# A change to a kernel

A Trainium2 kernel in raw Bass. Each change is traced through the code before it is run; then its result is given, and at the end why.

## The inputs

From the reference program:

~~~python
kernel_name = 'mk_gps_d1_gnn_r8_3ffd64'
~~~

The reference program's inputs, by name, type and shape:

~~~text
x: float32 [6250, 256]
src: int32 [106250]
dst: int32 [106250]
edge_weight: float32 [106250]
L0_gnn_weight: float32 [256, 256]
L0_mix_Wqkv: float32 [1536, 256]
L0_mix_Wout: float32 [256, 512]
L0_mix_bout: float32 [256]
L0_ffn_gate_w: float32 [256, 16]
L0_ffn_gate_b: float32 [16]
L0_ffn_w1: float32 [16, 256, 512]
L0_ffn_b1: float32 [16, 512]
L0_ffn_w2: float32 [16, 512, 256]
L0_ffn_b2: float32 [16, 256]
L0_ffn_gamma: float32 [256]
L0_ffn_beta: float32 [256]
~~~

## The kernel

This version passes the check below. Parts that the changes do not touch are left out, as marked.

~~~python
from contextlib import ExitStack
import concourse.bass as bass
from concourse import mybir
F32 = mybir.dt.float32
I32 = mybir.dt.int32
U32 = mybir.dt.uint32
ALU = mybir.AluOpType
ACT = mybir.ActivationFunctionType
AX = mybir.AxisListType
P = 128
N = 6250
D = 256
KD = D // P
CH = 7
NC = 7
NT = NC * CH
# ... lines 17 to 23 left out
GT = 3
WIN = 4
W = P // WIN
BT = GT * WIN
TILES = -(-EDGES // P)
NB = -(-TILES // BT)
NG = NB * WIN
ET = NB * BT
GW = 448
NW = NP // GW
ACT_ROWS = 5
E, F = 16, 512
FC = F // P
TS = 128
# ... lines 38 to 44 stand in the diff
NPOS = [(2 * n + E * (TS - 1)) // TS for n in ROWS_OF]
SURE = [-(-2 * n // TS) for n in ROWS_OF]
POS0 = [sum(NPOS[:p]) for p in range(NPART + 1)]
NPOSITIONS = POS0[NPART]
PART = [max(p for p in range(NPART) if PT[p] <= q) for q in range(NT)]
# ... lines 50 to 61 stand in the diff
def complete(q):
# ... lines 63 to 98 stand in the diff
        if not tiles or ready[tiles[0][0]] > b:
# ... lines 100 to 152 stand in the diff
GATES_BEFORE = [sum(b - a for o, (a, b) in enumerate(GROUPS) if _AT["gate", o] < _AT["mix", g]) for g in range(len(GROUPS))]
MIXES_BEFORE = [sum(b - a for o, (a, b) in enumerate(GROUPS) if _AT["mix", o] < _AT["gate", g]) for g in range(len(GROUPS))]
FIN_AT = {q: n for n, q in enumerate(q for f in FINS for q in range(*FIN[f]))}
assert MIXES == GATES == list(range(len(GROUPS)))
assert [w[1:] for w in ORDER if w[0] == "moe"] == [(p, j) for p in range(NPART) for j in range(NPOS[p])]
assert sorted(FIN_AT) == list(range(NT)) and FINS == [w[1] for w in ORDER if w[0] == "fin2"]
assert [w[1] for s in POOL_AFTER for w in s if w[0] == "pick"] == FINS
assert [w[1] for s in POOL_AFTER for w in s if w[0] == "scatter"] == list(range(NPART))
TURNS = [("kv", q) for q in range(NT)]
for _w in ORDER:
    if _w[0] in ("mix", "gate"):
        TURNS += [(_w[0], q) for q in range(*GROUPS[_w[1]])]
    if _w[0] == "rank":
# ... lines 166 to 172 stand in the diff
    return sum(g % 2 == s for g in range(POS0[p + 1]))
def rows_loaded(s, p):
    return sum(g % XB == s for g in range(POS0[p + 1]))
def gps_layer(nc, x, src, dst, first_dst, edge_w, gnn_w, wkv, wq, wout, bout, gate_w, gate_b,
# ... lines 177 to 179 left out
    ys = [nc.dram_tensor(f"results_by_slot{i}", (NPOS[i] * TS + (2 * P if i == NPART - 1 else 0), D), F32, kind="Internal").ap() for i in range(NPART)]
    with ExitStack() as ctx:
        def sb(name, shape, dt=F32):
            return ctx.enter_context(nc.sbuf_tensor(name, shape, dt))
        def sem(name):
            return ctx.enter_context(nc.semaphore(name))
        def sems(name, n):
            return [sem(f"{name}{i}") for i in range(n)]
        X2 = sb("X2", [P, NT, D])
        aggT = sb("aggT", [P, KD, NP])
# ... lines 190 to 196 stand in the diff
        KV_ROOM = KD * 2 * INNER + 2 * NJ * D + NJ * P + 3 * 2 * INNER
        MOE_ROOM = WB * (W1ROW + W2BROW) + 2 * (FC * TS + KD * TS) + XB * D
        room = sb("room", [P, max(KV_ROOM, MOE_ROOM)])
        def carve(space):
            at = [0]
            def take(*shape):
# ... lines 203 to 205 left out
                at[0] += n
                assert at[0] <= space.shape[1]
                piece = space[:, at[0] - n:at[0]]
# ... lines 209 to 217 left out
        ks = [take(INNER) for _ in range(2)]
        vs = [take(INNER) for _ in range(2)]
        take = carve(room[:, :])
        w1_sb = [take(W1ROW) for _ in range(WB)]
        w2_sb = [take(W2BROW) for _ in range(WB)]
        hT = [take(FC, TS) for _ in range(2)]
        xg = [take(D) for _ in range(XB)]
        xgT = [take(KD, TS) for _ in range(2)]
        R = E * MOST
        desk = sb("desk", [P, 6 * R + 2 * D + max(NPOS) * E])
        take = carve(desk[:, :])
# ... lines 229 to 234 stand in the diff
        relp = sb("relp", [P, NB])
        base_i = sb("base_i", [P, NB], I32)
        ident = sb("ident", [P, P])
        iota = sb("iota", [P, P])
# ... lines 239 to 241 left out
        bout_b = sb("bout_b", [P, D])
        gamma_b = sb("gamma_b", [P, D])
        beta_b = sb("beta_b", [P, D])
        gb_b = sb("gb_b", [P, E])
        logits = sb("logits", [P, MG, E])
        top8 = sb("top8", [P, MG, 8])
        top8_i = sb("top8_i", [P, MG, 8], U32)
        top = sb("top", [P, 2, NT])
# ... lines 250 to 255 stand in the diff
        f_r = sb("f_r", [P, FG])
        kv_var = [sb(f"kv_var{i}", [P, 2 * HEADS]) for i in range(2)]
        kv_r = sb("kv_r", [P, 2 * HEADS])
        kv_s = sb("kv_s", [P, HEADS])
        eps_t = sb("eps_t", [P, 1])
        slot_f = sb("slot_f", [P, 2, NT])
# ... lines 262 to 276 stand in the diff
        base_w = flat[:, NG:2 * NG]
        lowest = flat[:, 2 * NG:2 * NG + NB]
        base_b = flat[:, 2 * NG + NB:2 * NG + 2 * NB]
        ahead_w = flat[:, 2 * NG + 2 * NB:3 * NG + 2 * NB]
        gen_room = ring[:, GT:, :].rearrange("p a d -> p (a d)")
        iota_gen = gen_room[:, 0:GW]
        Sgen = gen_room[:, GW:(1 + GT) * GW].rearrange("p (t w) -> p t w", t=GT)
        ps = ctx.enter_context(nc.psum_tensor("ps", [P, 8, 512], F32))
        acc = [ps[:, i, 0:D] for i in range(2)]
        placed = [ps[:, i, D:2 * D] for i in range(2)]
        tps = ps[:, 2, 0:D]
        rps = [ps[:, 2, i * E * MOST:(i + 1) * E * MOST] for i in range(2)]
        dotps = ps[:, 3, :].rearrange("p (j e) -> p j e", j=NJ)
        wide = [ps[:, 4 + 2 * i:6 + 2 * i, :].rearrange("p a b -> p (a b)") for i in range(2)]
        lps = [ps[:, 3 + i, 0:D] for i in range(2)]
# ... lines 292 to 300 left out
        x_in = sems("x_in", NC + 1)
# ... lines 302 to 311 left out
        gen_gathered = sems("gen_gathered", GT)
# ... lines 313 to 316 left out
        gathered = sems("gathered", 2)
        compared = sem("compared")
        selected = sem("selected")
        batch_done = sem("batch_done")
        acc_copied = sem("acc_copied")
        pm_ready = sem("pm_ready")
        placed_done = sem("placed_done")
        agg_added = sem("agg_added")
        turned = sem("turned")
# ... lines 326 to 333 left out
        k_scaled = sem("k_scaled")
        dots_done = sem("dots_done")
        bd_done = sem("bd_done")
        t1_done = sem("t1_done")
# ... lines 338 to 344 stand in the diff
        y_bn = sem("y_bn")
        y_stats = sem("y_stats")
        y_std = sem("y_std")
        y_recip = sem("y_recip")
# ... lines 349 to 356 left out
        zero_out = sem("zero_out")
        scattered = sem("scattered")
        w_done = sem("w_done")
        xg_in = sems("xg_in", XB)
        xg_turned = sem("xg_turned")
        xg_copied = sem("xg_copied")
        w1_in = sems("w1_in", WB)
        w2_in = sems("w2_in", WB)
        l1_done = sem("l1_done")
        relu_done = sem("relu_done")
# ... lines 367 to 373 stand in the diff
        f_stats = sem("f_stats")
        f_std = sem("f_std")
# ... lines 376 to 382 stand in the diff
        def after_turn_used(eng, n):
            m = n - 2
            while m >= 0 and TURNS[m][0] == "rank":
                m -= 2
            if m >= 0:
                kind, q = TURNS[m]
                if kind == "kv":
                    eng.wait_ge(kv_done, q + 1)
                elif kind == "mix":
                    eng.wait_ge(mixed, MIX_AT[q] + 1)
                else:
                    eng.wait_ge(gated, GATE_AT[q] + 1)
        def where_taken(eng, p, j, work, done):
            g = POS0[p] + j
# ... lines 397 to 404 stand in the diff
                eng.sem_inc(done, 1)
        def run(stages, slot):
            for stage in SLOTS[slot]:
                if stage[0] in stages:
                    stages[stage[0]](*stage[1:])
        TABLES = [(dstrel[:, :].bitcast(I32), dst), (first_i, first_dst.to_broadcast([P, NG]))]
        CONSTS = [(ew[:, :], edge_w), (src_sb[:, :], src), (wkv_sb, wkv)]
        LATER = [(wq_sb, wq), (wout_sb, wout), (gnn_sb[:, :, :], gnn_w), (gate_sb[:, :, :], gate_w),
                 (bout_b[:, :], bout.to_broadcast([P, D])), (gamma_b[:, :], gamma.to_broadcast([P, D])),
                 (beta_b[:, :], beta.to_broadcast([P, D])), (gb_b[:, :], gate_b.to_broadcast([P, E]))]
# ... lines 415 to 418 left out
        def _(sp):
            sp.dma_start(X2[:, 0:2, :], rows_of(x, 0, 2)).then_inc(x_in[0], 16)
            sp.dma_start(X2[:, 2:CH, :], rows_of(x, 2, CH - 2)).then_inc(x_in[NC], 16)
            for o, i in TABLES:
                sp.dma_start(o, i).then_inc(tables_in, 16)
            for c in range(1, NC):
                sp.dma_start(X2[:, c * CH:(c + 1) * CH, :], rows_of(x, c * CH, CH)).then_inc(x_in[c], 16)
            for o, i in CONSTS:
                sp.dma_start(o, i).then_inc(consts_in, 16)
            for c in range(NC):
                sp.wait_ge(normed, ACT_ROWS * (c + 1))
                sp.wait_ge(dve_normed, c + 1)
                sp.dma_start(rows_of(table, c * CH, CH), X2[:, c * CH:(c + 1) * CH, :]).then_inc(table_out, 16)
# ... lines 432 to 466 left out
            def moe(p, j):
                if j == 0:
                    sp.wait_ge(slots_done, p + 1)
                    load_weights(p, 0)
                    sp.wait_ge(scattered, 32 * PT[p + 1])
# ... lines 472 to 476 left out
                load_weights(p, j + 2)
            def store(f):
                for i, q in enumerate(range(*FIN[f])):
                    sp.wait_ge(f_done, FIN_AT[q] + 1)
# ... lines 481 to 493 stand in the diff
            pool.memset(ones[:], 1.0).then_inc(pool_consts, 1)
            pool.memset(eps_t[:], EPS).then_inc(pool_consts, 1)
            pool.memset(aggT[:, :, :], 0.0).then_inc(pool_consts, 1)
            pool.memset(bd, 0.0).then_inc(pool_consts, 1)
# ... lines 498 to 507 left out
            ends = [b for b in range(1, NB) if begun(b) != begun(b - 1)] + [NB]
            for b0, b1 in zip([0] + ends, ends):
                low = pool.memset(lowest[:, b0:b1], float(begun(b0) * P))
# ... lines 511 to 514 left out
            with pool.If(bad > 0):
                with pool.Fori(0, NG) as g:
                    pool.wait_ge(gen_idx_in, 16 * (g + 1))
                    pool.sem_inc(pool_past)
                    for t in range(GT):
                        pool.indirect_dma_start(
                            out=ring[:, t, :], out_offset=None, in_=table,
# ... lines 522 to 524 left out
            def scatter(p):
                pool.wait_ge(slots_done, p + 1)
                pool.wait_ge(y_normed, GATE_AT[PT[p + 1] - 1] + 1)
                if p == 0:
                    pool.wait_ge(zero_out, 16 * 3)
# ... lines 530 to 532 left out
                for q in range(PT[p], PT[p + 1]):
                    for k in range(2):
                        pool.indirect_dma_start(
                            out=xs[p % 2], out_offset=bass.IndirectOffsetOnAxis(ap=slot_i[:, k, q:q + 1], axis=0),
                            in_=X2[:, q, :], in_offset=None).then_inc(scattered, 16)
            def pick(f):
                p, i = PART[FIN[f][0]], fin_buffer(f)
# ... lines 540 to 546 stand in the diff
                            out=pk[i][k][:, n, :], out_offset=None, in_=ys[p],
                            in_offset=bass.IndirectOffsetOnAxis(ap=slot_i[:, k, q:q + 1], axis=0),
                        ).then_inc(picked[i], 16)
            pool.wait_ge(consts_in, 16 * len(CONSTS))
            for b in range(NB):
                after(pool, batch_done, b - 1)
                for m in range(min(BT, TILES - b * BT)):
                    pool.indirect_dma_start(
                        out=ring[:, b % 2 * BT + m, :], out_offset=None, in_=table,
                        in_offset=bass.IndirectOffsetOnAxis(ap=src_sb[:, b * BT + m:b * BT + m + 1], axis=0),
                    ).then_inc(gathered[b % 2], 16)
                for stage in POOL_AFTER[b]:
                    {"scatter": scatter, "pick": pick}[stage[0]](stage[1])
            for stage in POOL_AFTER[NB]:
                {"scatter": scatter, "pick": pick}[stage[0]](stage[1])
        @block.scalar
        def _(act):
# ... lines 564 to 570 stand in the diff
                    act.activation(X2[:, q, :], X2[:, q, :], ACT.Identity, bias=nmr[:, q:q + 1],
                                   scale=rstd[:, q:q + 1]).then_inc(normed, 1)
            act.wait_ge(pool_consts, 11)
            def copy_turned(kind, q):
                n = TURN_AT[kind, q]
                act.wait_ge(turned, n + 1)
                after_turn_used(act, n)
                act.copy(tT[n % 2][:, :], tps).then_inc(turn_copied, 1)
            def zero_rows(t, rows):
                act.dma_start(t.rearrange("(p a) d -> p a d", p=P),
                              zeros.unsqueeze(1).to_broadcast([P, rows // P, D])).then_inc(zero_out, 16)
            def root(q):
                act.wait_ge(kv_var_done, q + 1)
                act.activation(kv_var[q % 2][:, :], kv_var[q % 2][:, :], ACT.Sqrt, bias=eps_t[:],
                               scale=1.0 / DH).then_inc(kv_std_done, 1)
            def kv(q):
                if q == 0:
                    copy_turned("kv", 0)
                if q + 1 < NT:
                    copy_turned("kv", q + 1)
# ... lines 591 to 593 left out
                after(act, kv_var_done, q)
                act.activation(sq, wide[q % 2], ACT.Square).then_inc(kv_squared, 1)
                after(act, dots_done, q - 1)
                act.copy(vs[q % 2], wide[q % 2][:, INNER:]).then_inc(v_copied, 1)
                if q in (2, 6):
                    zero_rows(xs[q // 4][:, :], XROWS[q // 4])
                if q == 10:
                    zero_rows(ys[NPART - 1][DUMMY:, :], 2 * P)
            def mid(_):
                root(NT - 1)
                act.wait_ge(t1_done, 1)
                act.copy(T1, wide[0].rearrange("p (j d) -> p j d", j=NJ)).then_inc(t1_copied, 1)
                act.wait_ge(m_done, 1)
                act.copy(M[:, :, :], wide[1][:, 0:KD * D].rearrange("p (k d) -> p k d", k=KD)).then_inc(m_copied, 1)
# ... lines 608 to 614 stand in the diff
                act.activation(rstd[:, a:b], mv[:, a:b, 1], ACT.Sqrt, bias=eps_t[:]).then_inc(y_std, 1)
                act.wait_ge(y_rstd, g + 1)
                def row(q):
                    act.wait_ge(w_done, GATE_AT[q] + 1)
                    act.activation(X2[:, q, :], X2[:, q, :], ACT.Identity, bias=nmr[:, q:q + 1],
                                   scale=rstd[:, q:q + 1]).then_inc(y_normed, 1)
                row(a)
                for q in range(a, b):
                    if q + 1 < b:
                        row(q + 1)
                    copy_turned("gate", q)
            def rank(p):
                nt = PT[p + 1] - PT[p]
                act.wait_ge(exp_in, p + 1)
                p1 = prob[:, 1, PT[p]:PT[p + 1]]
                act.activation(p1, p1, ACT.Exp).then_inc(exp_done, 1)
                act.wait_ge(turned, TURN_AT["rank", p] + 1)
                act.copy(before_me[:, 0:E * nt], rps[0][:, 0:E * nt])
                act.copy(tot[:, 0:E * nt], rps[1][:, 0:E * nt]).then_inc(turn_copied, 1)
            def xg_copy(g):
                act.wait_ge(xg_turned, g + 1)
                after(act, l1_done, g - 1)
                act.copy(xgT[g % 2], xgps.rearrange("p (k t) -> p k t", k=KD)).then_inc(xg_copied, 1)
# ... lines 638 to 641 left out
            def moe(p, j):
# ... lines 643 to 646 left out
                if j + 1 < NPOS[p]:
                    xg_copy(g + 1)
                def relu():
                    act.wait_ge(l1_done, g + 1)
                    after(act, l2_done, g - 1)
# ... lines 652 to 658 left out
                if j + 1 == NPOS[p]:
                    store_y(p, j)
            def fin2(f):
                n = FIN[f][1] - FIN[f][0]
                act.wait_ge(f_stats, FINS.index(f) + 1)
                act.activation(f_r[:, 0:n], f_mv[:, 0:n, 1], ACT.Sqrt, bias=eps_t[:]).then_inc(f_std, 1)
# ... lines 665 to 672 stand in the diff
            def stats_chunk(c):
                for j in range(CH):
                    if j == 0:
                        dve.wait_ge(x_in[c], 16)
                    if c == 0 and j == 2:
                        dve.wait_ge(x_in[NC], 16)
                    dve.bn_stats(bn[:, j, :], X2[:, c * CH + j, :])
                dve.drain()
                for j in range(CH):
                    dve.bn_aggr(mv[:, c * CH + j, :], bn[:, j, :])
                dve.drain().then_inc(stats_done, 1)
# ... lines 684 to 690 stand in the diff
                dve.drain().then_inc(rstd_done, 1)
                for q in range(c * CH + ACT_ROWS, (c + 1) * CH):
                    ins = dve.tensor_scalar(X2[:, q, :], X2[:, q, :], rstd[:, q:q + 1], nmr[:, q:q + 1],
                                            ALU.mult, ALU.add)
# ... lines 695 to 703 left out
            dve.tensor_copy(dstrel[:, :], dstrel[:, :].bitcast(I32))
            dve.drain()
            w3 = base_w.rearrange("p (b w) -> p b w", w=WIN)
            dve.tensor_tensor(w3, w3, lowest.unsqueeze(2).to_broadcast([P, NB, WIN]), ALU.max)
            dve.drain()
            dve.tensor_scalar(base_b, w3[:, :, 0], float(NP - P), None, ALU.min)
# ... lines 710 to 768 left out
            def select(b):
                cols = slice(b * BT, (b + 1) * BT)
                after(dve, batch_done, b - 1)
                dve.tensor_tensor(S[b % 2][:, :, :], iota[:, 0:W].unsqueeze(1).to_broadcast([P, BT, W]),
                                  dstrel[:, cols].unsqueeze(2).to_broadcast([P, BT, W]), ALU.is_equal).then_inc(compared, 1)
                after(dve, placed_done, b - 1)
                dve.tensor_scalar(Pm[b % 2][:, :], iota[:, :], relp[:, b:b + 1], None, ALU.is_equal).then_inc(pm_ready, 1)
                dve.wait_ge(compared, b + 1)
                dve.tensor_tensor(S[b % 2][:, :, :], S[b % 2][:, :, :],
                                  ew[:, cols].unsqueeze(2).to_broadcast([P, BT, W]), ALU.mult).then_inc(selected, 1)
            def add(b):
                start = dve.value_load(base_i[0:1, b:b + 1], min_val=0, max_val=NP - P)
                dve.wait_ge(placed_done, b + 1)
                after(dve, agg_added, b)
                win = aggT[:, :, bass.ds(start, P)]
                dve.tensor_tensor(win, win, placed[b % 2].rearrange("p (k n) -> p k n", k=KD), ALU.add).then_inc(agg_added, 1)
            def scale_k(q):
                dve.wait_ge(kv_std_done, q + 1)
                dve.reciprocal(kv_r[:, :], kv_var[q % 2][:, :]).then_inc(kv_r_done, 1)
                dve.wait_ge(kv_r_done, q + 1)
                dve.tensor_tensor(kv_s[:, :], kv_r[:, 0:HEADS], kv_r[:, HEADS:], ALU.mult).then_inc(kv_s_done, 1)
                dve.wait_ge(kv_s_done, q + 1)
                after(dve, dots_done, q - 1)
                dve.tensor_tensor(ks[q % 2].rearrange("p (h d) -> p h d", d=DH),
                                  wide[q % 2][:, 0:INNER].rearrange("p (h d) -> p h d", d=DH),
                                  kv_s[:, :].unsqueeze(2).to_broadcast([P, HEADS, DH]), ALU.mult).then_inc(k_scaled, 1)
            def kv(q):
# ... lines 796 to 798 left out
                dve.tensor_reduce(kv_var[q % 2][:, :], sq.rearrange("p (h d) -> p h d", d=DH), AX.X,
                                  ALU.add).then_inc(kv_var_done, 1)
            def mid(_):
                scale_k(NT - 1)
                dve.wait_ge(dots_done, NT)
                for a in range(2):
                    half = slice(a * DH, (a + 1) * DH)
                    dve.tensor_scalar(bd[half, :, half], dotps[half, :, half], 1.0 / N, None, ALU.mult).then_inc(bd_done, 1)
                dve.wait_ge(later_in, 16 * len(LATER))
# ... lines 808 to 815 stand in the diff
                def last(q):
                    dve.tensor_tensor(last_add[q], X2[:, q, :].rearrange("p (k n) -> p k n", k=KD),
                                      beta_b[:, :].rearrange("p (k n) -> p k n", k=KD), ALU.add).then_inc(w_done, 1)
                biased(a)
                for q in range(a, b):
                    if q + 1 < b:
# ... lines 822 to 828 stand in the diff
                dve.wait_ge(y_bn, MIX_AT[b - 1] + 1)
                for q in range(a, b):
                    agg = dve.bn_aggr(mv[:, q, :], bn[:, q - a, :])
                agg.then_inc(y_stats, 1)
                for q in range(a, b):
                    last(q)
            def gate(g):
                a, b = GROUPS[g]
                dve.wait_ge(y_std, g + 1)
                dve.reciprocal(rstd[:, a:b], rstd[:, a:b]).then_inc(y_recip, 1)
                dve.wait_ge(y_recip, g + 1)
                dve.scalar_tensor_tensor(out=nmr[:, a:b], in0=mv[:, a:b, 0], scalar=-1.0, in1=rstd[:, a:b],
                                         op0=ALU.mult, op1=ALU.mult).then_inc(y_rstd, 1)
                for q in range(a, b):
                    dve.wait_ge(gated, GATE_AT[q] + 1)
                    dve.tensor_tensor(logits[:, q - a, :], gps[GATE_AT[q] % 2][:, 0:E], gb_b[:, :], ALU.add).then_inc(logit_done, 1)
# ... lines 845 to 853 left out
                dve.drain()
            def views(p):
                nt = PT[p + 1] - PT[p]
                return nt, slice(PT[p], PT[p + 1]), [t[:, 0:E * nt] for t in (H1, H2, Hs, before_me, scan, tot)]
# ... lines 858 to 863 stand in the diff
                pidx, pad = small[:, 128:129], small[:, 129:130]
                if p == NPART - 1:
                    dve.tensor_scalar(pad, pidx, float(P - PADDED), None, ALU.is_ge)
                    dve.drain()
                    dve.tensor_scalar(small[:, 131:132], pad, -1.0, 1.0, ALU.mult, ALU.add)
                    dve.drain()
                    for h in (h1, h2):
                        h3 = h.rearrange("p (e i) -> p e i", e=E)
                        dve.tensor_scalar(h3[:, :, nt - 1], h3[:, :, nt - 1], small[:, 131:132], None, ALU.mult)
                dve.drain()
                dve.tensor_tensor(hs, h1, h2, ALU.add).then_inc(hot_done, 1)
            def slots(p):
                nt, cols, (h1, h2, hs, mine, sc, tt) = views(p)
                npos, pos0 = NPOS[p], POS0[p]
                sc3, tt3 = [t.rearrange("p (e i) -> p e i", e=E) for t in (sc, tt)]
                dve.wait_ge(turn_copied, TURN_AT["rank", p] + 1)
                dve.tensor_tensor_scan(sc, tt, tt, 0.0, ALU.add, ALU.max)
# ... lines 881 to 884 left out
                dve.tensor_tensor(cnt[:, 1:E], ends[:, 1:E], ends[:, 0:E - 1], ALU.subtract)
                dve.drain()
                cnt_i = small[:, 96:112].bitcast(I32)
                dve.tensor_scalar(cnt_i, cnt, float(TS - 1), None, ALU.add)
# ... lines 889 to 893 left out
                dve.tensor_tensor_scan(aend, pads, pads, 0.0, ALU.add, ALU.max)
# ... lines 895 to 897 left out
                cmp = cmp_t[0:1, 0:npos, :]
                dve.tensor_tensor(cmp, iota[0:1, 0:npos].unsqueeze(2).to_broadcast([1, npos, E]),
                                  aend[0:1].unsqueeze(1).to_broadcast([1, npos, E]), ALU.is_ge)
                dve.drain()
                dve.tensor_scalar(adj, adj, float(TS), None, ALU.mult)
                dve.tensor_tensor(sc, sc, tt, ALU.subtract)
                row = hs[0:1, 0:npos]
# ... lines 905 to 912 stand in the diff
                dve.tensor_scalar(used, row, float(E), None, ALU.is_lt)
                dve.drain()
                dve.tensor_tensor(sc3, sc3, adj.unsqueeze(2).to_broadcast([P, E, nt]), ALU.add)
                dve.scalar_tensor_tensor(out=fresh[:, pos0 + WB:pos0 + npos], in0=same, scalar=0.5, in1=used[:, WB:],
                                         op0=ALU.is_lt, op1=ALU.mult)
                dve.drain()
                dve.tensor_tensor(mine, mine, sc, ALU.add)
                dve.drain()
                for h in (h1, h2):
                    dve.tensor_tensor(h, h, mine, ALU.mult)
                dve.drain()
                for k, h in enumerate((h1, h2)):
                    dve.tensor_reduce(slot_f[:, k, cols], h.rearrange("p (e i) -> p i e", e=E), AX.X, ALU.add)
                dve.drain()
                if p == NPART - 1:
                    pidx, pad, dummy = small[:, 128:129], small[:, 129:130], small[:, 130:131]
                    dve.tensor_scalar(dummy, pidx, 2.0, float(DUMMY), ALU.mult, ALU.add)
                    dve.drain()
                    for k in range(2):
                        dve.tensor_scalar(small[:, 132 + k:133 + k], dummy, float(k), None, ALU.add)
# ... lines 933 to 946 left out
            def moe_y(p, j):
# ... lines 948 to 951 left out
                dve.tensor_tensor(yo[s], ops, w2_sb[g % WB][:, W2ROW:], ALU.add).then_inc(y_done, 1)
# ... lines 953 to 957 left out
            def fin1(f):
                a, b = FIN[f]
                i, n0 = fin_buffer(f), FIN_AT[a]
                dve.wait_ge(picked[i], 32 * (fin_before(f) + b - a))
                for n in range(b - a):
                    q, z = a + n, zt[i][:, n, :]
                    dve.scalar_tensor_tensor(out=z, in0=z, scalar=prob[:, 0, q:q + 1], in1=X2[:, q, :],
                                             op0=ALU.mult, op1=ALU.add).then_inc(f_half, 1)
                for n in range(b - a):
                    q, z = a + n, zt[i][:, n, :]
                    dve.wait_ge(f_half, n0 + n + 1)
                    dve.scalar_tensor_tensor(out=z, in0=pk[i][1][:, n, :], scalar=prob[:, 1, q:q + 1], in1=z,
                                             op0=ALU.mult, op1=ALU.add).then_inc(f_summed, 1)
                for n in range(b - a):
                    dve.wait_ge(f_summed, n0 + n + 1)
                    dve.bn_stats(f_bn[:, n, :], zt[i][:, n, :]).then_inc(f_bn_done, 1)
# ... lines 974 to 977 left out
            def fin2(f):
                a, b = FIN[f]
                i, n0 = fin_buffer(f), FIN_AT[a]
                dve.wait_ge(f_stats, FINS.index(f) + 1)
                for n in range(b - a):
                    z = zt[i][:, n, :]
                    dve.scalar_tensor_tensor(out=z, in0=z, scalar=f_mv[:, n, 0:1], in1=gamma_b[:, :],
                                             op0=ALU.subtract, op1=ALU.mult).then_inc(f_scaled, 1)
                dve.wait_ge(f_std, FINS.index(f) + 1)
                dve.reciprocal(f_r[:, 0:b - a], f_r[:, 0:b - a]).then_inc(f_recip, 1)
                dve.wait_ge(f_recip, FINS.index(f) + 1)
                for n in range(b - a):
# ... lines 990 to 992 left out
                    dve.scalar_tensor_tensor(out=z, in0=z, scalar=f_r[:, n:n + 1], in1=last_add[q],
                                             op0=ALU.mult, op1=ALU.add).then_inc(f_done, 1)
            select(0)
            for b in range(NB + 1):
                if b + 1 < NB:
                    select(b + 1)
                if b:
                    add(b - 1)
                run({"kv": kv, "mid": mid, "mix": mix, "gate": gate, "rank": rank, "slots": slots, "moe": moe,
                     "fin1": fin1, "fin2": fin2}, b)
        @block.tensor
        def _(pe):
            def edges(b):
                pe.wait_ge(selected, b + 1)
                pe.wait_ge(gathered[b % 2], 16 * sum(min(BT, TILES - o * BT) for o in range(b % 2, b + 1, 2)))
                after(pe, agg_added, b - 1)
                for t in range(GT):
                    for w in range(WIN):
                        m = w * GT + t
                        mm = pe.matmul(acc[b % 2][w * W:(w + 1) * W, :], S[b % 2][:, m, :], ring[:, b % 2 * BT + m, :],
                                       start=(t == 0), stop=(t == GT - 1), skip_group_check=True,
                                       tile_position=(0, w * W))
                mm.then_inc(batch_done, 1)
            def place(b):
# ... lines 1017 to 1023 stand in the diff
                n = TURN_AT[kind, q]
                after(pe, turn_copied, n)
                for k in range(KD):
                    mm = pe.transpose(tps[:, k * P:(k + 1) * P], rows[:, k * P:(k + 1) * P], ident[:])
                mm.then_inc(turned, 1)
            def kv_mm(q):
                n = TURN_AT["kv", q]
                pe.wait_ge(turn_copied, n + 1)
                after(pe, k_scaled, q - 1)
                after(pe, v_copied, q - 1)
                for h in range(2):
                    for k in range(KD):
                        mm = pe.matmul(wide[q % 2][:, h * 512:(h + 1) * 512], tT[n % 2][:, k * P:(k + 1) * P],
                                       wkv_sb[:, k, h * 512:(h + 1) * 512], start=(k == 0), stop=(k == KD - 1))
                mm.then_inc(kv_done, 1)
            def dots(q):
                pe.wait_ge(k_scaled, q + 1)
                pe.wait_ge(v_copied, q + 1)
                for a in range(NJ):
                    mm = pe.matmul(dotps[:, a, :], vs[q % 2][:, a * P:(a + 1) * P], ks[q % 2][:, a * P:(a + 1) * P],
                                   start=(q == 0 and a == 0), stop=False, skip_group_check=True)
                mm.then_inc(dots_done, 1)
            def kv(q):
# ... lines 1047 to 1053 left out
            def mid(_):
# ... lines 1055 to 1058 left out
                for a in range(NJ):
                    mm = pe.matmul(wide[0][:, a * D:(a + 1) * D], bd[:, a, :], wout_sb[:, a, :], start=True, stop=True)
                mm.then_inc(t1_done, 1)
                pe.wait_ge(t1_copied, 1)
                for k in range(KD):
                    for a in range(NJ):
                        mm = pe.matmul(wide[1][:, k * D:(k + 1) * D], wq_sb[:, a, k * P:(k + 1) * P], T1[:, a, :],
                                       start=(a == 0), stop=(a == NJ - 1))
                mm.then_inc(m_done, 1)
                pe.wait_ge(m_copied, 1)
            def mix(g):
                a, b = GROUPS[g]
                turn("mix", a, X2[:, a, :])
                for q in range(a, b):
# ... lines 1073 to 1076 left out
                    pe.wait_ge(agg_added, complete(q))
# ... lines 1078 to 1081 left out
                    for k in range(KD):
                        mm = pe.matmul(lps[n % 2], aggT[:, k, q * P:(q + 1) * P], gnn_sb[:, k, :], start=False, stop=(k == KD - 1))
                    mm.then_inc(mixed, 1)
            def gate(g):
# ... lines 1086 to 1090 left out
                for q in range(a, b):
# ... lines 1092 to 1097 left out
                    for k in range(KD):
                        mm = pe.matmul(gps[n % 2], tT[t % 2][:, k * P:(k + 1) * P], gate_sb[:, k, :],
                                       start=(k == 0), stop=(k == KD - 1))
                    mm.then_inc(gated, 1)
            def rank(p):
# ... lines 1103 to 1105 left out
                for k, by in enumerate((upper, ones)):
                    mm = pe.matmul(rps[k][:, 0:E * nt], by[:, :], Hs[:, 0:E * nt], start=True, stop=True, skip_group_check=True)
                mm.then_inc(turned, 1)
            def xg_turn(g):
                pe.wait_ge(xg_in[g % XB], 16 * (g // XB + 1))
                after(pe, xg_copied, g)
                for k in range(KD):
                    mm = pe.transpose(xgps[:, k * TS:(k + 1) * TS], xg[g % XB][:, k * P:(k + 1) * P], ident[:])
                mm.then_inc(xg_turned, 1)
            def layer1(p, j):
                g, s = POS0[p] + j, (POS0[p] + j) % 2
                def products():
# ... lines 1118 to 1120 left out
                    for f in range(FC):
                        for k in range(KD):
                            mm = pe.matmul(hps[:, f * TS:(f + 1) * TS], w1_sb[g % WB][:, k * F + f * P:k * F + (f + 1) * P],
                                           xgT[s][:, k, :], start=(k == 0), stop=(k == KD - 1))
                    mm.then_inc(l1_done, 1)
                where_taken(pe, p, j, products, l1_done)
            def layer2(p, j):
                g, s = POS0[p] + j, (POS0[p] + j) % 2
                def products():
# ... lines 1130 to 1132 left out
                    for f in range(FC):
                        mm = pe.matmul(ops, hT[s][:, f, :], w2_sb[g % WB][:, f * D:(f + 1) * D], start=(f == 0), stop=(f == FC - 1))
                    mm.then_inc(l2_done, 1)
# ... lines 1136 to 1156 left out
            with pe.If(bad > 0):
                with pe.Fori(0, NG) as g:
                    with pe.Fori(0, NW) as v:
# ... lines 1160 to 1163 left out
                        for t in range(GT):
                            for f in range(KD):
                                mm = pe.matmul(ps[:, 4 + f, 0:GW], ring[:, t, f * P:(f + 1) * P], Sgen[:, t, :],
                                               start=(t == 0), stop=(t == GT - 1), skip_group_check=True)
                        mm.then_inc(gen_done, 1)
# ... lines 1169 to 1219 left out
~~~

## The check

Each version is built for the chip and then run in the instruction-level simulator with its race detector on. The run must end, and the outputs must be finite and agree with the reference within bounds. A version can fail by a data race, a semaphore race, a deadlock, NaN or inf, wrong values, a read of memory that it has not written, or a refusal by the build. The simulator fills memory that was never written with NaN and refuses most reads of bytes that still belong to an earlier tile.

## Change 1, to the kernel above

~~~diff
--- before.py
+++ after.py
@@ -38,7 +38,7 @@
 W1ROW = KD * F + FC
 W2ROW = FC * D
 W2BROW = W2ROW + D
-PT = (0, 14, 26, 35, 42, NT)
+PT = (0, 16, 30, 42, NT)
 NPART = len(PT) - 1
 MOST = max(b - a for a, b in zip(PT, PT[1:]))
 ROWS_OF = [min(N, PT[p + 1] * P) - PT[p] * P for p in range(NPART)]
@@ -50,12 +50,11 @@
 XROWS = [max(NPOS[i::2]) * TS + 2 * P for i in range(2)]
 DUMMY = NPOS[-1] * TS
 WB = 3
-XA = 6
 XB = 4
 MG = 2
 GROUPS = [(a + i, min(a + i + MG, b)) for a, b in zip(PT, PT[1:]) for i in range(0, b - a, MG)]
-FG = 4
-FB = 3
+FG = 2
+EB, TB = 1, 6
 FIN = [(a + i, min(a + i + FG, b)) for a, b in zip(PT, PT[1:]) for i in range(0, b - a, FG)]
 FIN_OF = [[f for f in range(len(FIN)) if PART[FIN[f][0]] == p] for p in range(NPART)]
 SLACK = 6
@@ -63,36 +62,45 @@
     return min(NB, -(-(EDGES * P * (q + 1) + N * P * SLACK) // (N * P * BT)))
 def begun(b):
     return sum(complete(q) <= b for q in range(NT))
-GATHER, EDGES_PE, KV_PE, MID_PE, MIX_PE, GATE_PE, TAKEN_PE, LEFT_PE = 1.254, 2.1, 5.0, 11.0, 2.1, 1.0, 3.75, 1.5
-LAG = 3.0
+GATHER, SCATTER = 1.254, 1.28
+EDGES_PE, KV_PE, MID_PE, MIX_PE, GATE_PE, TAKEN_PE, LEFT_PE = 2.4, 5.0, 11.0, 2.2, 1.0, 3.9, 1.6
+LAG, BEHIND = 6.0, 8.0
 def plan():
     slots = [[] for _ in range(NB + 1)]
     pool = [[] for _ in range(NB + 1)]
-    kvs = list(range(NT))
-    mixes, gates, routes = list(range(len(GROUPS))), [], []
-    tiles, ready = [], {}
-    landed, now = 0.0, 0.0
-    todo, begun_fins = list(range(len(FIN))), []
-    def emit(work, b, part_ready):
-        if routes:
-            what, p = routes.pop(0)
+    kvs, mixes, gates, routes = list(range(NT)), list(range(len(GROUPS))), [], []
+    tiles, ready, mixed_at, over = [], {}, {}, {}
+    fins, opened = list(range(len(FIN))), []
+    now, landed = 0.0, 0.0
+    def pool_time(b):
+        n = sum(2 * (PT[w[1] + 1] - PT[w[1]]) if w[0] == "scatter" else 2 * (FIN[w[1]][1] - FIN[w[1]][0]) for w in pool[b])
+        return SCATTER * n
+    def gate_due(b, hurry):
+        if not gates:
+            return False
+        return hurry or now >= mixed_at[gates[0]] + BEHIND
+    def one(work, b, hurry):
+        if routes and (hurry or now >= routes[0][2]):
+            what, p, _ = routes.pop(0)
             work.append((what, p))
             if what == "slots":
-                ready[p] = b + 4
-                pool[min(b + 3, NB)].append(("scatter", p))
+                at = min(b + 2 - (not tiles), NB)
+                ready[p] = at + 1
+                pool[at].append(("scatter", p))
                 tiles.extend((p, j) for j in range(NPOS[p]))
             return 0.5
-        if len(gates) > 1 or gates and not (mixes and complete(GROUPS[mixes[0]][1] - 1) <= b):
+        if gate_due(b, hurry):
             g = gates.pop(0)
             work.append(("gate", g))
             if GROUPS[g][1] in PT:
                 p = PART[GROUPS[g][0]]
-                routes.extend([("rank", p), ("slots", p)])
+                routes.extend([("rank", p, now + 4.0), ("slots", p, now + 8.0)])
             return GATE_PE * (GROUPS[g][1] - GROUPS[g][0])
-        if mixes and complete(GROUPS[mixes[0]][1] - 1) <= b:
+        if mixes and complete(GROUPS[mixes[0]][1] - 1) <= b and len(gates) < 3:
             g = mixes.pop(0)
             gates.append(g)
             work.append(("mix", g))
+            mixed_at[g] = now + MIX_PE
             return MIX_PE * (GROUPS[g][1] - GROUPS[g][0])
         return 0.0
     def expert(work, b):
@@ -100,53 +108,77 @@
             return 0.0
         p, j = tiles.pop(0)
         work.append(("moe", p, j))
+        if j == NPOS[p] - 1:
+            over[p] = b
         return TAKEN_PE if j < SURE[p] + 9 else LEFT_PE
+    free_from = [0] * EB
     for b in range(NB):
         landed += GATHER * BT
         now = max(now, landed) + EDGES_PE
-        until = landed + GATHER * (BT + sum(2 * (PT[w[1] + 1] - PT[w[1]]) for w in pool[b])) + LAG
+        until = landed + GATHER * BT + pool_time(b) + LAG
+        work = slots[b]
+        for f, at in opened:
+            if at == b:
+                work.append(("fin1", f))
+        if fins and PART[FIN[fins[0]][0]] in over and over[PART[FIN[fins[0]][0]]] < b and b + 5 < NB:
+            buffer = len(opened) % EB
+            if free_from[buffer] <= b + 1:
+                f = fins.pop(0)
+                pool[b + 1].append(("pick", f))
+                opened.append((f, b + 3))
+                free_from[buffer] = b + 5
         while now < until:
             before = now
             if kvs:
-                slots[b].append(("kv", kvs.pop(0)))
+                work.append(("kv", kvs.pop(0)))
                 now += KV_PE
                 if not kvs:
                     slots[b + 1].append(("mid", 0))
                 continue
             if ("mid", 0) in slots[b + 1]:
                 break
-            if slots[b] == [("mid", 0)]:
+            if work == [("mid", 0)]:
                 now += MID_PE
-            now += emit(slots[b], b, ready)
-            now += expert(slots[b], b)
+            now += one(work, b, False)
+            now += expert(work, b)
+            if now == before:
+                now += one(work, b, True)
             if now == before:
                 break
-        landed += GATHER * sum(2 * (PT[w[1] + 1] - PT[w[1]]) for w in pool[b])
-    tail = slots[NB]
-    while mixes or gates or routes:
-        emit(tail, NB - 1 if False else NB, ready)
-        if len(tiles) and ready[tiles[0][0]] < NB + 3:
-            expert(tail, NB + 3)
-    def next_fin():
-        if begun_fins:
-            tail.append(("fin2", begun_fins.pop()))
-        if todo and (PART[FIN[todo[0]][0]] < (tiles[0][0] if tiles else NPART)):
-            begun_fins.append(todo[0])
-            tail.append(("fin1", todo.pop(0)))
-    while tiles:
-        next_fin()
-        for _ in range(3):
-            expert(tail, NB + 4)
-    while todo or begun_fins:
-        next_fin()
-    picks = [("pick", w[1]) for w in tail if w[0] == "fin1"]
-    pool[NB] = [w for w in pool[NB] if w[1] < NPART - 1] + picks[:2] + [("scatter", NPART - 1)] + picks[2:]
+        work += [("fin2", f) for f, at in opened if at == b]
+        landed += pool_time(b)
+    tail, end, last = slots[NB], pool[NB], NPART - 1
+    assert not end
+    rows_at, waiting, closing = None, [], []
+    while mixes or gates or routes or tiles or fins or waiting or closing:
+        before = now
+        if mixes or gates or routes:
+            now += one(tail, NB, not tiles)
+            if end and end[-1] == ("scatter", last):
+                landed = max(landed, now) + 2 * SCATTER * (NT - PT[last])
+                rows_at, ready[last] = landed + 4.0, 0
+        if tiles and (tiles[0][0] < last or rows_at is not None and now >= rows_at):
+            now += expert(tail, NB + 9)
+        if closing:
+            tail.append(("fin2", closing.pop()))
+        elif waiting and waiting[0][1] <= now:
+            closing.append(waiting[0][0])
+            tail.append(("fin1", waiting.pop(0)[0]))
+        while fins and len(waiting) < 4 and PART[FIN[fins[0]][0]] in over and (rows_at is not None or len(waiting) < 2):
+            f = fins.pop(0)
+            end.append(("pick", f))
+            landed = max(landed, now + (4.0 if PART[FIN[f][0]] == last else 0.0)) + 2 * SCATTER * (FIN[f][1] - FIN[f][0])
+            waiting.append((f, landed + 3.0))
+        if now == before:
+            now += 1.0
+        assert now < 5000.0
     return slots, pool
 SLOTS, POOL_AFTER = plan()
 ORDER = [w for s in SLOTS for w in s]
 MIXES = [w[1] for w in ORDER if w[0] == "mix"]
 GATES = [w[1] for w in ORDER if w[0] == "gate"]
 FINS = [w[1] for w in ORDER if w[0] == "fin1"]
+EARLY_FINS = sum(w[0] == "fin1" for b in range(NB) for w in SLOTS[b])
 MIX_AT = {q: n for n, q in enumerate(q for g in MIXES for q in range(*GROUPS[g]))}
 GATE_AT = {q: n for n, q in enumerate(q for g in GATES for q in range(*GROUPS[g]))}
 _AT = {w[:2]: n for n, w in enumerate(ORDER)}
@@ -166,7 +198,8 @@
         TURNS.append(("rank", _w[1]))
 TURN_AT = {t: n for n, t in enumerate(TURNS)}
 def fin_buffer(f):
-    return FINS.index(f) % FB
+    n = FINS.index(f)
+    return n % EB if n < EARLY_FINS else EB + (n - EARLY_FINS) % TB
 def fin_before(f):
     return sum(FIN[g][1] - FIN[g][0] for g in FINS[:FINS.index(f)] if fin_buffer(g) == fin_buffer(f))
 def positions_with(s, p):
@@ -190,7 +223,7 @@
         ring = sb("ring", [P, 2 * BT, D])
         S = [sb(f"S{i}", [P, BT, W]) for i in range(2)]
         Pm = [sb(f"Pm{i}", [P, P]) for i in range(2)]
-        accs = [sb(f"accs{i}", [P, D]) for i in range(2)]
+        accs = sb("accs", [P, D])
         tT = [sb(f"tT{i}", [P, D]) for i in range(2)]
         gnn_sb = sb("gnn_sb", [P, KD, D])
         M = sb("M", [P, KD, D])
@@ -229,6 +262,7 @@
         H1, H2, Hs, before_me, scan, tot = [take(R) for _ in range(6)]
         cmp_t = take(max(NPOS), E)
         yo = [take(D) for _ in range(2)]
+        fin_room = sb("fin_room", [P, EB * 2 * FG, D])
         dstrel = sb("dstrel", [P, ET])
         ew = sb("ew", [P, ET])
         src_sb = sb("src_sb", [P, ET], I32)
@@ -250,6 +284,7 @@
         bn = sb("bn", [P, CH, 6])
         mv = sb("mv", [P, NT, 2])
         rstd = sb("rstd", [P, NT])
+        std0 = sb("std0", [P, NT])
         nmr = sb("nmr", [P, NT])
         f_bn = sb("f_bn", [P, FG, 6])
         f_mv = sb("f_mv", [P, FG, 2])
@@ -262,15 +297,15 @@
         prob = sb("prob", [P, 2, NT])
         slot_i = sb("slot_i", [P, 2, NT], I32)
         etab = sb("etab", [1, NPOSITIONS], I32)
-        taken = sb("taken", [1, NPOSITIONS], I32)
         fresh = sb("fresh", [1, NPOSITIONS], I32)
         small = sb("small", [P, 144])
         flag = sb("flag", [1, 1], I32)
         idx_gen = sb("idx_gen", [P, GT], I32)
         dst_gen = sb("dst_gen", [P, GT])
         last_add = [aggT[:, :, q * P:(q + 1) * P] for q in range(NT)]
-        pk = [[ring[:, (2 * i + k) * FG:(2 * i + k + 1) * FG, :] for k in range(2)] for i in range(FB)]
-        zt = [pk[i][0] for i in range(FB)]
+        pk = [[fin_room[:, (2 * i + k) * FG:(2 * i + k + 1) * FG, :] for k in range(2)] for i in range(EB)]
+        pk += [[ring[:, (2 * i + k) * FG:(2 * i + k + 1) * FG, :] for k in range(2)] for i in range(TB)]
+        zt = [p[0] for p in pk]
         zeros = desk[:, 0:D]
         flat = desk[:, D:]
         first_i = flat[:, 0:NG].bitcast(I32)
@@ -338,7 +373,6 @@
         t1_copied = sem("t1_copied")
         m_done = sem("m_done")
         m_copied = sem("m_copied")
-        x_again = sems("x_again", XA)
         x_biased = sem("x_biased")
         mixed = sem("mixed")
         x2_done = sem("x2_done")
@@ -367,7 +401,7 @@
         l2_done = sem("l2_done")
         y_done = sem("y_done")
         ys_out = sems("ys_out", 2)
-        picked = sems("picked", FB)
+        picked = sems("picked", EB + TB)
         f_half = sem("f_half")
         f_summed = sem("f_summed")
         f_bn_done = sem("f_bn_done")
@@ -376,7 +410,7 @@
         f_recip = sem("f_recip")
         f_scaled = sem("f_scaled")
         f_done = sem("f_done")
-        f_out = sems("f_out", FB)
+        f_out = sems("f_out", EB + TB)
         def after(eng, s, n):
             if n > 0:
                 eng.wait_ge(s, n)
@@ -397,8 +431,8 @@
             if j < SURE[p]:
                 work()
                 return
-            some = eng.value_load(taken[0:1, g:g + 1], min_val=0, max_val=1)
-            with eng.If(some > 0):
+            expert = eng.value_load(etab[0:1, g:g + 1], min_val=0, max_val=E)
+            with eng.If(expert < E):
                 work()
             with eng.Else():
                 eng.wait_ge(done, g)
@@ -481,13 +515,19 @@
                     sp.dma_start(out[q * P:(q + 1) * P, :], zt[fin_buffer(f)][:, i, :]).then_inc(f_out[fin_buffer(f)], 16)
             late = []
             def fin2(f):
-                for o in late:
-                    store(o)
-                late[:] = [f]
+                if FINS.index(f) >= EARLY_FINS:
+                    for o in late:
+                        store(o)
+                    late.clear()
+                late.append(f)
             for b in range(NB + 1):
+                for f in late:
+                    store(f)
+                late.clear()
                 run({"moe": moe, "fin2": fin2}, b)
-            store(late[0])
-            for i in range(FB):
+            for f in late:
+                store(f)
+            for i in range(EB + TB):
                 sp.wait_ge(f_out[i], 16 * sum(FIN[f][1] - FIN[f][0] for f in FINS if fin_buffer(f) == i))
         @block.gpsimd
         def _(pool):
@@ -540,7 +580,8 @@
                 for s in range(2):
                     pool.wait_ge(ys_out[s], 16 * positions_with(s, p))
                 after(pool, f_out[i], 16 * fin_before(f))
-                pool.wait_ge(batch_done, NB)
+                if i >= EB:
+                    pool.wait_ge(batch_done, NB)
                 for n, q in enumerate(range(*FIN[f])):
                     for k in range(2):
                         pool.indirect_dma_start(
@@ -564,7 +605,7 @@
             act.wait_ge(pool_consts, 2)
             for c in range(NC):
                 act.wait_ge(stats_done, c + 1)
-                act.activation(rstd[:, c * CH:(c + 1) * CH], mv[:, c * CH:(c + 1) * CH, 1], ACT.Sqrt,
+                act.activation(std0[:, c * CH:(c + 1) * CH], mv[:, c * CH:(c + 1) * CH, 1], ACT.Sqrt,
                                bias=eps_t[:]).then_inc(std_done, 1)
                 act.wait_ge(rstd_done, c + 1)
                 for q in range(c * CH, c * CH + ACT_ROWS):
@@ -608,7 +649,6 @@
             def mix(g):
                 for q in range(*GROUPS[g]):
                     copy_turned("mix", q)
-                    act.dma_start(X2[:, q, :], x[q * P:(q + 1) * P, :]).then_inc(x_again[q % XA], 16)
             def gate(g):
                 a, b = GROUPS[g]
                 act.wait_ge(y_stats, g + 1)
@@ -665,8 +705,8 @@
             for b in range(NB + 1):
                 if b < NB:
                     act.wait_ge(batch_done, b + 1)
-                    after(act, placed_done, b - 1)
-                    act.copy(accs[b % 2][:, :], acc[b % 2]).then_inc(acc_copied, 1)
+                    after(act, placed_done, b)
+                    act.copy(accs[:, :], acc[b % 2]).then_inc(acc_copied, 1)
                 run({"kv": kv, "mid": mid, "mix": mix, "gate": gate, "rank": rank, "moe": moe, "fin2": fin2}, b)
         @block.vector
         def _(dve):
@@ -684,7 +724,7 @@
             def scale_chunk(c):
                 cols = slice(c * CH, (c + 1) * CH)
                 dve.wait_ge(std_done, c + 1)
-                dve.reciprocal(rstd[:, cols], rstd[:, cols])
+                dve.reciprocal(rstd[:, cols], std0[:, cols])
                 dve.drain()
                 dve.scalar_tensor_tensor(out=nmr[:, cols], in0=mv[:, cols, 0], scalar=-1.0, in1=rstd[:, cols],
                                          op0=ALU.mult, op1=ALU.mult)
@@ -808,8 +848,9 @@
             def mix(g):
                 a, b = GROUPS[g]
                 def biased(q):
-                    dve.wait_ge(x_again[q % XA], 16 * (q // XA + 1))
-                    dve.tensor_tensor(X2[:, q, :], X2[:, q, :], bout_b[:, :], ALU.add).then_inc(x_biased, 1)
+                    dve.wait_ge(turned, TURN_AT["mix", q] + 1)
+                    dve.scalar_tensor_tensor(out=X2[:, q, :], in0=X2[:, q, :], scalar=std0[:, q:q + 1], in1=bout_b[:, :],
+                                             op0=ALU.mult, op1=ALU.add).then_inc(x_biased, 1)
                 def stats(q):
                     dve.wait_ge(x2_done, MIX_AT[q] + 1)
                     dve.bn_stats(bn[:, q - a, :], X2[:, q, :]).then_inc(y_bn, 1)
@@ -822,7 +863,8 @@
                         biased(q + 1)
                     dve.wait_ge(mixed, MIX_AT[q] + 1)
                     dve.wait_ge(x_biased, MIX_AT[q] + 1)
-                    dve.tensor_tensor(X2[:, q, :], X2[:, q, :], lps[MIX_AT[q] % 2], ALU.add).then_inc(x2_done, 1)
+                    dve.scalar_tensor_tensor(out=X2[:, q, :], in0=X2[:, q, :], scalar=mv[:, q, 0:1], in1=lps[MIX_AT[q] % 2],
+                                             op0=ALU.add, op1=ALU.add).then_inc(x2_done, 1)
                     if q > a:
                         stats(q - 1)
                 stats(b - 1)
@@ -858,6 +900,8 @@
             def rank(p):
                 nt, cols, (h1, h2, hs, _, _, _) = views(p)
                 dve.tensor_tensor(prob[:, 1, cols], top[:, 1, cols], top[:, 0, cols], ALU.subtract).then_inc(exp_in, 1)
+                if p == 0:
+                    dve.wait_ge(zero_out, 16 * 3)
                 for k, h in enumerate((h1, h2)):
                     dve.tensor_tensor(h.rearrange("p (e i) -> p e i", e=E), iota[:, 0:E].unsqueeze(2).to_broadcast([P, E, nt]),
                                       slot_f[:, k, cols].unsqueeze(1).to_broadcast([P, E, nt]), ALU.is_equal)
@@ -905,8 +949,7 @@
                 dve.tensor_reduce(row, cmp, AX.X, ALU.add)
                 dve.drain()
                 dve.tensor_tensor(adj, adj, cnt, ALU.subtract)
-                dve.tensor_scalar(etab[:, pos0:pos0 + npos], row, float(E - 1), None, ALU.min)
-                dve.tensor_scalar(taken[:, pos0:pos0 + npos], row, float(E), None, ALU.is_lt)
+                dve.tensor_copy(etab[:, pos0:pos0 + npos], row)
                 same = Hs[0:1, 64:64 + npos - WB]
                 dve.tensor_tensor(same, row[:, WB:], row[:, 0:npos - WB], ALU.is_equal)
                 used = cmp_t[0:1, 0:3, :].rearrange("p a b -> p (a b)")[:, 0:npos]
@@ -1017,7 +1060,7 @@
                 pe.wait_ge(acc_copied, b + 1)
                 pe.wait_ge(pm_ready, b + 1)
                 for k in range(KD):
-                    mm = pe.matmul(placed[b % 2][:, k * P:(k + 1) * P], accs[b % 2][:, k * P:(k + 1) * P], Pm[b % 2][:, :],
+                    mm = pe.matmul(placed[b % 2][:, k * P:(k + 1) * P], accs[:, k * P:(k + 1) * P], Pm[b % 2][:, :],
                                    start=True, stop=True, skip_group_check=True)
                 mm.then_inc(placed_done, 1)
             def turn(kind, q, rows):
~~~

### Trace

Step 1, the diff in order.
- `PT` goes to (0,16,30,42,49): NPART 4, MOST 16.
- `XA` goes; FG 4→2; FB becomes EB=1, TB=6.
- `plan()` is rewritten: early fins inside slots, later ones in the tail.
- `fin_buffer` has two ranges.
- `accs` is one buffer; `fin_room` and `std0` are new; `taken` goes; `pk`/`zt` have 7 buffers.
- `x_again` goes; `picked` and `f_out` have 7 each.
- `where_taken` reads `etab`.
- SP stores early fins at the next slot's start.
- `pick` waits for `batch_done` only if `i >= EB`.
- ACT writes std into `std0`; its x reload is gone; its copy to `accs` waits on `placed_done, b`.
- DVE takes the reciprocal from `std0`, restores x from normalized rows, waits on `zero_out` in rank 0, and copies `row` to `etab`.
- PE place reads the single `accs`.

Step 2, sizes from PT. Rows are 2048, 1792, 1536, 874. NPOS = (2n+2032)//128 = 47, 43, 39, 29, so NPOSITIONS is 158. R = 256. `rps` spans 2*256 = 512 fp32, exactly bank 2. `used` takes `cmp_t[0:1, 0:3, :]`, 48 elements, and npos is at most 47. `same` ends at 64+44 = 108, inside Hs. Groups of 2 split 16, 14 and 12 cleanly; the 7 ends with a group of one. All fit.

Step 3, `zeros = desk[:, 0:D]` against H1. H1 is now desk[0:256], the very source of three `zero_rows` DMAs (q = 2, 6, 10). Can rank 0 overwrite it early? `dve.wait_ge(zero_out, 16 * 3)` stands before the first write of h1, and 48 is the full count of all three. Closed.

Step 4, single `accs`. For b=0, ACT waits batch_done 1 and copies. PE place(0) waits acc_copied 1. For b=1, ACT waits batch_done 2 and placed_done 1, so place(0) has completed its read. For a middle b=30 it waits placed_done 30, places 0..29. WAR is ordered. Is there a cycle? It needs place(b-1) on PE before PE's stages of slot b. PE's loop is left out, but DVE runs `add(b - 1)` before `run(..., b)`, and mixes in slot b may need `agg_added` = complete(q) <= b, which needs placed_done b. So that order is already required. edges(b) needs agg_added b-1, from DVE slot b-1 or earlier. No cycle. ACT reads bank b%2 while place(b-1) writes the other bank.

Step 5, restoring x. Normalized row = (x-mean)/std0, with std0 = sqrt(var+eps). `biased` gives X2*std0+bout, and the next instruction adds `mv[:, q, 0:1]` and lps. Is the mean still the first one? `bn_aggr(mv[:, q, :])` runs after all x2 of the group (y_bn waits on stats, which wait on x2_done). Each q is mixed once, so yes. Is `std0` preserved? Gate writes its Sqrt to `rstd`, not `std0`. DVE observed std_done in scale_chunk. Operands: one PSUM tensor (lps), an SBUF tensor and an SBUF [P,1] scalar; this keeps the Trainium skill's PSUM rule of at most one PSUM tensor input for VectorE.

Step 6, WAR on X2 in `biased`. PE's transpose reads X2[:, q]; `dve.wait_ge(turned, TURN_AT["mix", q] + 1)` is incremented by the second transpose itself. `table_out` DMAs also read X2; gathers from the table, then gathered, batch_done, acc_copied, placed_done reach DVE before any mix. The wait that holds gathers behind table_out is in left-out lines, but a gather reading the table needs it. Could waiting on turned deadlock? For group (0,1), PE turns 0 at once, and turn 1 waits on ACT's turn_copied. ACT's reuse wait concerns turn n-2, kv or an earlier group. Neither needs biased(1). `x2_done` still waits x_biased for the same-engine RAW.

Step 7, more mixes pending (up to 3 groups). Counters y_stats, y_std and y_rstd run in group order, and MIXES and GATES are asserted equal to the range. rstd, nmr and mv are per q. bn is reused on DVE after aggregation. TURNS, GATES_BEFORE and MIXES_BEFORE are recomputed from ORDER. Closed for the printed lines.

Step 8, early fins. If the moe of p ended before slot b, pick goes in pool b+1, fin1 in slot b+3, fin2 at that slot's end, store at the start of slot b+4, buffer free for a pick in pool b+5 or later. The pick waits f_out at 16*fin_before; for the second early fin that is 32, both stores. Nothing behind gather b+5 is needed for slot b+4's store. The ring is not touched: `fin_room` holds 4 rows of D. `picked[i]` reaches 32*2 = 64 for the first fin, four DMAs, all waited. Skipping batch_done for i=0 is safe.

Step 9, tail fins. Ring rows: 6*2*2 = 24 = 2*BT, behind batch_done NB. At pick f at most f-3..f-1 wait, f-4 may be closing, and fin2(f-5) has been emitted, which stores f-6. Buffer reuse is six back, so the store precedes in SP order, and no later scatter is needed for it. f_bn, f_mv and f_r are shared: closing holds one fin, and fin2(f) is always before fin1(f+1); early spacing is at least 4 slots.

Step 10, scatter timing. xs[p%2] needs part p-2 read; parts 2 and 3 need 0 and 1 over. The `EDGES` line is left out, but the inputs give 106250 edges, 17 a node: part 1 becomes complete 19 slots after part 0, far more than 47 tiles take. `assert not end` needs scatter 2 before slot NB; complete(41) is then 60 of 70.

Step 11, `etab` may now be 16. `where_taken` allows max E, and work runs only if less than E. `load_weights` is left out; `fresh` is 0 whenever row >= E through `used`, and the first 3 positions are below SURE (14 at least). Whether its value_load sits outside the If with a tighter bound is not visible.

Step 12, space. fin_room +4096, desk +1024, std0 +196, accs -1024, less in f_bn and f_mv: about +4.2 KB. With that edge count, the visible tensors make roughly 210,000 bytes against about 212,800; some tensors are left out, so an exact total cannot be formed. Semaphores: -6+8 = +2.

Step 13, weighing. No printed line yields a fault. The remaining risks are the SBUF total, the hidden bound in `load_weights` and the plan's asserts. The riskiest new access is the in-place restore of X2 in `biased`, closed by the wait on `turned`. A pass is forecast.

Verdict before the run: it passes the check (chance of passing: 75 in 100).

### Result

The version passed the check. It also gave the right result on a Trainium2 chip.

## Why change 1 passed

A near version failed with a data race:

~~~text
RaceCondition: Single-core race (core 0)
WRITE(desk) without proper synchronization with prior op READ(desk) that updates zero_out to 16, but this WRITE only waited on zero_out >= 0. The prior op is SDMA packets on HWDGE queue of Activation (qActDynamicHW) engines 0,1,2,3,4,5,6,7,8,9,10,11,12,13,14,15 (#0 on engine 0).
Prior Instruction I-9787 : ACT DMACopy out=[dt.float32@rows_by_slot0_set:[[256, 6272], [1, 1], [1, 256]]] in=[dt.float32@desk_set:[[2800, 128], [0, 49], [1, 256]]] queue=qActDynamicHW mode=Copy oob_is_err=True cce_op=AluOpType.bypass single_packet=False ant_dge_precooked=False  update:S[zero_out]+=16
[cut]
~~~

From that version to this one:

~~~diff
--- before.py
+++ after.py
@@ -901,4 +901,6 @@
                 nt, cols, (h1, h2, hs, _, _, _) = views(p)
                 dve.tensor_tensor(prob[:, 1, cols], top[:, 1, cols], top[:, 0, cols], ALU.subtract).then_inc(exp_in, 1)
+                if p == 0:
+                    dve.wait_ge(zero_out, 16 * 3)
                 for k, h in enumerate((h1, h2)):
                     dve.tensor_tensor(h.rearrange("p (e i) -> p e i", e=E), iota[:, 0:E].unsqueeze(2).to_broadcast([P, E, nt]),
~~~

The riskiest spot is `desk`. `zeros = desk[:, 0:D]` is the source of the three `zero_rows` DMAs that ACT issues at q = 2, 6 and 10. H1 is the first `take(R)` of the same tensor, with R = 16*16 = 256, so `rank(0)` overwrites exactly those 256 columns.

The deciding rule comes from the code and the message: a VectorE write over a DMA's source needs a wait that covers the earlier DMA's read. `dve.wait_ge(zero_out, 16 * 3)` before the first `is_equal` covers all three DMAs. The only other printed zero_out wait is Pool's, in `scatter`, which follows `slots_done` and so comes too late for rank.

The near version lacks just those two lines. Its message names a READ(desk) by an ACT DMA into `rows_by_slot0_set` and a write that had waited only for zero_out >= 0. The extract cuts off the writing instruction, but H1 in `rank(0)` is the first printed write over those columns after the zero DMAs, and the added wait stands directly before it.

The starting kernel had no such wait either. Likely protection there, not run in isolation: ACT issued the `x_again` reloads after the zero DMAs, and DVE waited on them in `biased`. The Trainium skill's DMA page says a semaphore increment lands only after every earlier write of that SDMA engine, and a 128-partition tile uses all 16. The change removed the reloads and their waits.

The restored x is closed by the wait on `turned`.

The trace in hindsight. The forecast was right. Step 3 decided it: it found H1 on top of `zeros` and closed it with the full count of 48. It did not notice that the removed `x_again` wait had likely been the old protection.

Step 4 is false in "ACT reads bank b%2 while place(b-1) writes the other bank": `after(act, placed_done, b)` precedes the copy, so place(b-1) has already finished.

Step 12's "about +4.2 KB" is also false: it leaves out the removed `taken` (173 positions, 692 bytes) and the shorter `etab` and `fresh` (15 positions, 60 bytes each), so the printed tensors grow by about 3.4 KB.

Steps 6, 11 and 12 rested partly on left-out lines. The pass settles the space, the plan's asserts, and for this run the bound on the `etab` load and the order of gathers behind `table_out`.

To carry over. When a change removes a DMA and the wait on it, list the earlier DMAs on that queue whose completion the wait also implied. Then check every reuse of their source buffers, such as scratch carved over a zero block, for a wait of its own.
